# A change to a kernel

A Trainium2 kernel in Tile. Each change is traced through the code before it is run; then its result is given, and at the end why.

## The inputs

From the reference program:

~~~python
kernel_name = 'mk_adj_preln_d2_adj_128_7406d0'
~~~

The reference program's inputs, by name, type and shape:

~~~text
x: float32 [16, 1024, 128]
adj: float32 [16, 1024, 1024]
nodemask: int32 [16, 1024]
L0_gnn_Wq: float32 [128, 128]
L0_gnn_bq: float32 [128]
L0_gnn_Wk: float32 [128, 128]
L0_gnn_bk: float32 [128]
L0_gnn_Wv: float32 [128, 128]
L0_gnn_bv: float32 [128]
L0_gnn_Wo: float32 [128, 128]
L0_gnn_bo: float32 [128]
L1_gnn_Wr1: float32 [128, 128]
L1_gnn_Wx1: float32 [128, 128]
L1_gnn_b1: float32 [128]
L1_gnn_g1: float32 [128]
L1_gnn_be1: float32 [128]
L1_gnn_Wr2: float32 [128, 128]
L1_gnn_Wx2: float32 [128, 128]
L1_gnn_b2: float32 [128]
L1_gnn_g2: float32 [128]
L1_gnn_be2: float32 [128]
L1_gnn_Wr3: float32 [128, 128]
L1_gnn_Wx3: float32 [128, 128]
L1_gnn_b3: float32 [128]
L1_gnn_g3: float32 [128]
L1_gnn_be3: float32 [128]
L1_gnn_Wl: float32 [384, 128]
L1_gnn_bl: float32 [128]
~~~

## The kernel

This version passes the check below. Parts that the changes do not touch are left out, as marked.

~~~python
import math
from contextlib import ExitStack
from functools import partial
import concourse.bass as bass
import concourse.tile as tile
from concourse import mybir
from concourse.masks import make_identity, make_upper_triangular
from concourse._compat import with_exitstack
F32 = mybir.dt.float32
BF = mybir.dt.bfloat16
F16 = mybir.dt.float16
U8 = mybir.dt.uint8
I32 = mybir.dt.int32
# ... lines 14 to 16 left out
PSUM = bass.MemoryType.PSUM
DRAM = bass.MemoryType.DRAM
P = 128
LN_EPS = 1e-5
# ... lines 21 to 27 left out
def swept(ctx: ExitStack, tc: tile.TileContext, t: dict, out: bass.AP, flag: bass.AP):
    nc = tc.nc
    x, adj, nodemask = t["x"], t["adj"], t["nodemask"]
    B, N, D = x.shape
    H = 8
    HD = D // H
    NB = N // P
    HB = NB // 2
    HN = N // 2
    const = ctx.enter_context(tc.tile_pool(name="const", bufs=1))
    dram = ctx.enter_context(tc.tile_pool(name="dram", bufs=1, space=DRAM))
# ... lines 39 to 41 left out
    aT_d = [[dram.tile([P, NB, HN], F32, name=f"aT_d{b}_{c}") for c in range(2)] for b in range(B)]
    ident = const.tile([P, P], F32, name="ident")
    make_identity(nc, ident)
    ident_bf = const.tile([P, P], BF, name="ident_bf")
    nc.vector.tensor_copy(ident_bf, ident)
    ones = const.tile([P, P], F32, name="ones")
    nc.vector.memset(ones, 1.0)
    ln_eps = const.tile([P, 1], F32, name="ln_eps")
    nc.vector.memset(ln_eps, LN_EPS)
    def bcast_vec(where, name):
        v = where.tile([P, D], F32, name=f"bc_{name}")
        nc.sync.dma_start(v, t[name].partition_broadcast(P))
        return v
    def mid(ap, n):
        return ap.unsqueeze(1).to_broadcast([P, n, ap.shape[-1]])
    def last(ap, d):
        return ap.unsqueeze(2).to_broadcast([P, ap.shape[-1], d])
# ... lines 59 to 77 stand in the diff
            ps_tile.rearrange("p k d -> p (k d)"), ones3, pieces.unsqueeze(1).to_broadcast([3, n, D]),
            start=True, stop=False,
        )
    mr_d = [dram.tile([P, NB, N], BF, name=f"mr_d{b}") for b in range(B)]
    kill = const.tile([P, B, NB], F32, name="kill")
    mf = const.tile([P, B * NB], F32, name="mf")
    shared = ctx.enter_context(tc.tile_pool(name="shared", bufs=1))
    def edges(L, b, c, queue, where):
        turn = ((L * B + b) * 2 + c) % 4
        aT = where.tile([P, NB, HN], F32, name=f"aT_{L}_{b}_{c}", tag=f"aT{turn}", bufs=1)
        queue.dma_start(aT, aT_d[b][c])
        mrs = []
        for h in range(2):
            mr = shared.tile([P, HB, HN], BF, name=f"mr_{L}_{b}_{c}_{h}", tag="mr", bufs=4)
            queue.dma_start(mr, mr_d[b][:, h * HB : (h + 1) * HB, c * HN : (c + 1) * HN])
            mrs.append(mr)
        return aT, mrs
    def masks(aT, mrs):
        def piece(h, j):
            part = aT[:, h * HB + j : h * HB + j + 2, :].rearrange("p j n -> p (j n)")
            nc.vector.scalar_tensor_tensor(
                part, mrs[h][:, j : j + 2, :].rearrange("p j n -> p (j n)"), 0.0, part, ALU.is_equal, ALU.mult
            )
        return [partial(piece, h, j) for h in range(2) for j in range(0, HB, 2)]
    mf2 = const.tile([P, B * NB], F32, name="mf2")
    bn_eps = const.tile([P, 1], F32, name="bn_eps")
    nc.vector.memset(bn_eps, BN_EPS)
    norms = const.tile([P, 3, 2], F32, name="norms")
    minus_half = const.tile([P, NB], F32, name="minus_half")
    nc.vector.memset(minus_half, -0.5)
    ps_s = ctx.enter_context(tc.tile_pool(name="ps_s", bufs=2, space=PSUM))
    ps_o = ctx.enter_context(tc.tile_pool(name="ps_o", bufs=1, space=PSUM))
    ps_m = ctx.enter_context(tc.tile_pool(name="ps_m", bufs=1, space=PSUM))
    ps_d = ctx.enter_context(tc.tile_pool(name="ps_d", bufs=1, space=PSUM))
    ahead = {}
    def first_part(p1):
        pool = p1.enter_context(tc.tile_pool(name="p1", bufs=2))
        one = p1.enter_context(tc.tile_pool(name="p1one", bufs=1))
# ... lines 116 to 145 stand in the diff
        own = one.tile([P, 2], F32, name="own")
        nc.vector.tensor_reduce(
            own,
            ident.rearrange("p (j g d) -> p g j d", g=2, d=HD),
            AX.XY,
            ALU.add,
# ... lines 152 to 187 stand in the diff
                        dst[:, j, :], src[:, j, :], AF.Relu, bias=rs[:, 1, j : j + 1], scale=rs[:, 0, j : j + 1]
                    )
        def prepare(b):
# ... lines 191 to 223 stand in the diff
                    nc.tensor.matmul(
                        pv[:, i, :], hT[:, n : n + P], wts["Wv"], start=False, stop=(i == HB - 1)
                    )
                yield "evict"
# ... lines 228 to 240 stand in the diff
                yield from what(1)
            yield "half 0"
            qTs.append(pool.tile([P, 2, HN], F32, name=f"qT_{b}_1", tag="qT"))
            yield True
            yield from query(1)
        def conclude(b, c, acc, xt):
            yield False
            cx = small.tile([P, HB, H, HD], F32, name=f"cx_{b}_{c}", tag="cx", bufs=1)
            oTs = []
            for g in range(2):
                oT = small.tile([P, HN], F32, name=f"oT_{b}_{c}_{g}", tag="oT", bufs=2)
                nc.scalar.copy(oT, acc[g])
                oTs.append(oT)
            for g in range(2):
                yield True
                on = ps_m.tile([P, HB, 4, 32], F32, name=f"on_{b}_{c}_{g}", tag="m")
                for i in range(HB):
                    nc.tensor.transpose(
                        on[:, i, :, :].rearrange("p h d -> p (h d)"), oTs[g][:, i * P : (i + 1) * P], ident
                    )
                yield "evict by VectorE"
                rd = small.tile([P, HB, 4], F32, name=f"rd_{b}_{c}_{g}", tag="rd", bufs=2)
                nc.vector.reciprocal(rd.unsqueeze(3), on[:, :, :, HD : HD + 1])
# ... lines 264 to 284 left out
            part = xt[:, c * HB : (c + 1) * HB, :]
# ... lines 286 to 291 left out
        def begin_sage():
# ... lines 293 to 298 left out
            for i in range(2):
                ys.append(shared.tile([P, NB, D + 1], F32, name=f"y_{i}", tag="xin", bufs=3))
# ... lines 301 to 303 left out
            for what in (incoming_first, given):
                for c in range(2):
                    yield True
                    yield from what(0, 0, c, hT, "y")
        ready = {}
        beside = []
        def take_on(steps, at):
            beside.insert(at, [steps, next(steps)])
        def go_on_with(*kinds):
            for steps in beside[::-1] if kinds == ("first",) else beside:
                if steps[1] in kinds:
                    steps[1] = next(steps[0], None)
                    if steps[1] is None:
                        beside.remove(steps)
                    return
        def attention():
            late = None
            def values(acc, v1, m, g, es, ws):
                for j in range(4):
                    nc.tensor.matmul(
                        acc[g][32 * j : 32 * j + 32, :], v1[:, m, 2 * j + g, :],
                        ws[j // 2][:, j % 2, :], start=(m == 0), stop=False,
                    )
                for j in range(4):
                    nc.tensor.matmul(
# ... lines 329 to 345 stand in the diff
                b, c, m = turns[i]
                a = tiles.pop(i)
                pa = ps_m.tile([P, 512], F32, name=f"pa_{b}_{c}_{m}", tag="m")
                for k in range(HB):
                    nc.tensor.transpose(pa[:, k * P : (k + 1) * P], a[:, k, :], ident)
                yield
                aT = pool.tile([P, 1, HN], F32, name=f"aT_{b}_{c}_{m}", tag="aT", bufs=3)
                nc.scalar.copy(aT[:, 0, :], pa)
                nc.sync.dma_start(aT_d[b][c][:, m, :], aT[:, 0, :])
                nomask = pool.tile([P, 4, HN], BF, name=f"nomask_{b}_{c}_{m}", tag="nomask", bufs=3)
                nc.scalar.activation(
                    nomask[:, 0, :], aT[:, 0, :], AF.Relu, bias=1.0, scale=-1e38, accum_out=zeros[:, i : i + 1]
                )
                for r in range(1, 4):
# ... lines 360 to 375 stand in the diff
                    if c == 0:
                        xt, qTs, kT, v1 = ready.pop(b)
                    acc = [ps_o.tile([P, HN], F32, name=f"acc_{b}_{c}_{g}", tag=f"acc{g}") for g in range(2)]
                    if c == 0 and b + 1 < B:
                        take_on(prepare(b + 1), len(beside))
                    if c == 1 and b + 1 == B:
                        take_on(begin_sage(), len(beside))
                if c == 1 and m == HB + 1:
                    load_x(b + 2)
                load(i + 3)
                aT, nomask = tiles.pop(i)
                for g in range(2):
                    scs = [
                        ps_s.tile([P, 2, HN], F32, name=f"sc_{b}_{c}_{m}_{g}_{q}", tag="sc")
                        for q in range(2)
                    ]
                    for j in range(4):
                        for r in range(4):
                            rows, to = slice(32 * r, 32 * r + 32), 32 * ((r + j) % 4)
# ... lines 395 to 398 left out
                    for j in range(4):
                        rows = slice(32 * j, 32 * j + 32)
                        nc.tensor.matmul(
                            scs[j // 2][:, j % 2, :], kT[rows, mm], qTs[c][rows, g, :],
                            start=False, stop=True, tile_position=(32 * j, 0),
                        )
                    go_on_with(f"half {c}")
                    if g == 0:
                        go_on_with("first")
                        turning = turn_over(i + 2)
                        next(turning, None)
                    else:
# ... lines 411 to 416 stand in the diff
                        nc.scalar.activation(e, scs[q], AF.Exp, scale=1.0 / math.sqrt(HD))
                        es.append(e)
                    go_on_with("evict by VectorE")
                    for q in range(2):
                        w = pool.tile([P, 2, HN], F32, name=f"w_{b}_{c}_{m}_{g}_{q}", tag="w", bufs=4)
                        nc.vector.tensor_tensor(w, es[q], aT.to_broadcast([P, 2, HN]), ALU.mult)
                        ws.append(w)
                    late = (acc, v1, m, g, es, ws)
                    if m == 0 and g == 0 and i > 0:
                        take_on(conclude(*done), 1 if c == 0 else 0)
                        go_on_with(False)
                    go_on_with("evict")
                    if g == 0:
                        next(turning, None)
                    go_on_with(False)
                    yield
                done = (b, c, acc, xt)
            values(*late)
            assert not beside
            ready["last"] = conclude(*done)
        upto = one.tile([P, P], BF, name="upto")
        make_upper_triangular(nc, upto, 1.0, diag=True)
        beyond = one.tile([P, P], BF, name="beyond")
        make_upper_triangular(nc, beyond, 1.0, diag=False)
        one_bf = one.tile([P, 1], BF, name="one_bf")
        nc.vector.memset(one_bf, 1.0)
        changed = one.tile([P, NB * B], F32, name="changed")
        MAGIC = 1.5 * 2.0**23
        def each(ap):
            return ap.unsqueeze(1).to_broadcast([P, B, P])
        def each_half(ap):
            return ap.unsqueeze(1).to_broadcast([P, B // 2, P])
        def dilation():
            rks = [shared.tile([P, B // 2, N + 2], BF, name=f"rk{i}", tag=f"aT{i}") for i in range(2)]
            for rk in rks:
                nc.gpsimd.memset(rk[:, :, 0:2], 0)
            def rk(b, lo, hi):
                return rks[b // (B // 2)][:, b % (B // 2), lo:hi]
            blocks = {}
            def open_block(k):
                left = small.tile([P, B], F32, name=f"left_{k}", tag="left", bufs=2)
                right = signs[:, k, 1, :]
                if k == 0:
                    nc.vector.memset(left, 0.0)
                if k == NB - 1:
# ... lines 462 to 473 stand in the diff
                if n1 < N:
                    nc.scalar.activation(
                        rk(b, 2 + n1, N + 2), ad[:, n1:], AF.Sign, accum_out=blocks[k][1][:, b : b + 1]
                    )
            def fetch_removed(k, b):
                if k > 0:
                    gl = shared.tile([P, N], BF, name=f"gl_{k}_{b}", tag="gl", bufs=2)
                    nc.sync.dma_start(gl[:, : k * P], mr_d[b][:, k, : k * P])
                    blocks[k][3][b] = gl
            def survive(k, b):
                if k > 0:
                    part = rk(b, 2, 2 + k * P)
                    nc.vector.scalar_tensor_tensor(
                        part, part, 0.0, blocks[k][3].pop(b)[:, : k * P], ALU.add, ALU.is_gt,
                        accum_out=blocks[k][0][:, b : b + 1],
                    )
            def last_two(k):
                for b in (B - 2, B - 1):
# ... lines 492 to 500 stand in the diff
                n0 = k * P
                n1 = n0 + P
                left, right = blocks[k][:2]
                dgs = [rks[i][:, :, 2 + n0 : 2 + n1] for i in range(2)]
                halves = [slice(0, B // 2), slice(B // 2, B)]
                up = shared.tile([P, B, P], BF, name=f"up_{k}", tag="mr", bufs=4)
                go_on = shared.tile([P, B, P], BF, name=f"go_on_{k}", tag="mr", bufs=4)
                nc.gpsimd.memset(go_on, 1.0)
                nc.gpsimd.memset(go_on[:, :, 0:1], 0.0)
                for dg, hb in zip(dgs, halves):
                    nc.vector.tensor_tensor(up[:, hb, :], dg, each_half(upto), ALU.mult)
                next(late, None)
                yield 1.3, 1
                w = shared.tile([P, B, P], F16, name=f"w_{k}", tag="mr", bufs=4)
                pd = None
                for hb in halves:
# ... lines 517 to 522 left out
                    next(late, None)
# ... lines 524 to 526 left out
                valid = shared.tile([P, B, P], BF, name=f"valid_{k}", tag="mr", bufs=4)
                cs = small.tile([P, 6, B], F32, name=f"cs_{k}", tag="cs", bufs=2)
                total, most, half, onw, last1, prev = (cs[:, i, :] for i in range(6))
# ... lines 530 to 555 left out
                final = shared.tile([P, B, P], BF, name=f"final_{k}", tag="mr", bufs=4)
# ... lines 557 to 560 left out
                hit = shared.tile([P, B, P], BF, name=f"hit_{k}", tag="mr", bufs=4)
# ... lines 562 to 567 left out
                for r in range(ROUNDS):
# ... lines 569 to 573 left out
                    else:
                        if r - 1 in full:
                            rest = gone[:, B : 2 * B]
# ... lines 577 to 687 left out
        def beside_attention():
# ... lines 689 to 693 left out
            for i, _ in enumerate(attention()):
# ... lines 695 to 704 left out
                if i + 2 >= n_att:
                    pieces = masks(*ahead[0])
# ... lines 707 to 711 left out
        def judge():
# ... lines 713 to 733 left out
    def bank(name, tag):
        where, tag = banks[tag]
        return where.tile([P, 512], F32, name=name, tag=tag)
    places = [("Wr1", "Wx1", "Wr2", "Wx2"), ("Wr3", "Wx3", "Wl0", "Wl1"), ("Wl2", "bl")]
    wts = {}
    def load_weights(i):
        w4 = shared.tile([P, 4, D], F32, name=f"weights_{i}", tag="gl" if i < 2 else "gm", bufs=2)
        for j, name in enumerate(places[i]):
            wts[name] = w4[:, j, :]
            if name == "bl":
                nc.gpsimd.dma_start(wts[name], t["L1_gnn_bl"].partition_broadcast(P))
            elif name[:2] == "Wl":
                l = int(name[2])
                nc.gpsimd.dma_start(wts[name], t["L1_gnn_Wl"][l * P : (l + 1) * P, :])
            else:
                nc.gpsimd.dma_start(wts[name], t[f"L1_gnn_{name}"])
    ys = []
    def sums_so_far(L, b):
        if L == 2:
            return outs[b // 4][:, b % 4]
        prev = shared.tile([P, NB, D], F32, name=f"acc_{L}_{b}", tag="s", bufs=2)
        nc.gpsimd.dma_start(prev, x1_d[b] if L == 0 else acc_d[0][b])
        return prev
    def add_bias(b, prev):
# ... lines 758 to 766 stand in the diff
            n = (c * HB + i) * P
            nc.tensor.matmul(py[:, i, :], hT[:, n : n + P], wts[f"Wl{L}"], start=True, stop=True)
        yield
        k0 = c * HB
        n = HB // 2 if L == 2 and c == 1 else HB
        for i in range(n):
            k = k0 + i
            nc.vector.scalar_tensor_tensor(
                prev[:, k, :], py[:, i, :], mf2[:, b * NB + k : b * NB + k + 1], prev[:, k, :],
                ALU.mult, ALU.add,
            )
        if n < HB:
            tmp = late["pool"].tile([P, HB, D], F32, name=f"tmp_{b}", tag="mine")
            for i in range(n, HB):
                k = b * NB + k0 + i
                nc.scalar.mul(tmp[:, i, :], py[:, i, :], mf2[:, k : k + 1])
            nc.vector.tensor_tensor(prev[:, k0 + n :, :], prev[:, k0 + n :, :], tmp[:, n:, :], ALU.add)
        if L == 2:
            nc.sync.dma_start(
                out[b, c * HN : (c + 1) * HN].rearrange("(k p) d -> p k d", p=P), prev[:, k0 : k0 + HB, :]
            )
        elif c == 1:
            nc.gpsimd.dma_start(acc_d[L][b], prev)
    def whole(steps):
        for _ in steps:
# ... lines 792 to 797 left out
    def incoming_first(L, b, c, hT, tag="n"):
        pt = bank(f"ht_{b}_{c}", tag)
# ... lines 800 to 809 left out
    def given(L, b, c, hT, tag="n"):
# ... lines 811 to 816 left out
    def nodes(L, b, c, hT, aT):
        y = ys[b % 2]
        k0 = b * NB + c * HB
        width = D + 1 if L == 0 else D
        own = bank(f"own_{L}_{b}_{c}", "o").rearrange("p (k d) -> p k d", d=D)
# ... lines 822 to 826 left out
        def evict():
# ... lines 828 to 869 left out
        pt = bank(f"pt_{L}_{b}_{c}", "t")
# ... lines 871 to 874 left out
        nc.vector.bn_stats(late["stats"][:, 2 * b + c, :], pt)
        yield "end"
    turns = [(L, b, c) for L in range(3) for b in range(B) for c in range(2)]
    def fetch(i):
        if i < len(turns) and i not in ahead:
            ahead[i] = edges(*turns[i], nc.sync, shared if i % 4 < 3 else late["pool"])
    def go(steps, *names):
        for name in names:
            assert next(steps) == name
    late = {}
    hTs = []
    def move_in():
        late["pool"] = ctx.enter_context(tc.tile_pool(name="p2", bufs=2))
        fetch(3)
        for b in range(B):
            hTs.append(late["pool"].tile([P, N], F32, name=f"hT{b}", bufs=1))
        late["small"] = ctx.enter_context(tc.tile_pool(name="p2small", bufs=3))
        load_weights(2)
        for i in range(3):
            nc.gpsimd.dma_start(norms[:, i, 0:1], t[f"L1_gnn_g{i + 1}"].rearrange("(d o) -> d o", o=1))
            nc.gpsimd.dma_start(norms[:, i, 1:2], t[f"L1_gnn_be{i + 1}"].rearrange("(d o) -> d o", o=1))
        late["rdeg"] = late["small"].tile([P, B * NB], F32, name="rdeg", bufs=1)
# ... lines 897 to 907 stand in the diff
        for L in range(3):
            if L > 0:
                new_stats(L)
                hT = shared.tile([P, N], F32, name=f"h_{L}_0", tag="ad", bufs=2)
                for c in range(2):
                    incoming(L, 0, c, hT, affine)
                for c in range(2):
                    whole(given(L, 0, c, hT))
            before = None
            for b in range(B):
                more = b + 1 < B
                if more:
                    hTn = shared.tile([P, N], F32, name=f"h_{L}_{b + 1}", tag="ad", bufs=2)
                prev = sums_so_far(L - 1, b) if L > 0 else None
                for c in range(2):
                    i = (L * B + b) * 2 + c
                    for n in range(i, i + 4 if late else i + 3):
                        fetch(n)
                    beside = [nothing] * 3
                    if c == 0 and more:
                        beside[0] = partial(incoming, L, b + 1, 0, hTn, affine)
                        beside[1] = partial(incoming, L, b + 1, 1, hTn, affine)
                        beside[2] = lambda: whole(given(L, b + 1, 0, hTn))
                    if c == 1 and more:
                        beside[0] = lambda: whole(given(L, b + 1, 1, hTn))
                    parts = []
                    if c == 1 and L > 0:
                        parts = [output_part(L - 1, b, h, hT, prev, "y" if more or h == 0 else "o") for h in range(2)]
# ... lines 936 to 941 stand in the diff
                    this = nodes(L, b, c, hT, ahead.pop(i)[0])
                    go(this, "own")
                    if before:
                        go(before, "scaled")
                    beside[0]()
                    if i < 4:
                        next(last_rows, None)
                    go(this, "sums")
                    if i < 4:
# ... lines 951 to 956 stand in the diff
                    pieces[1]()
                    if before:
                        go(before, "result")
                    beside[1]()
                    go(this, "sums")
                    if i < 4:
# ... lines 963 to 968 stand in the diff
                    pieces[3]()
                    if before:
                        go(before, "end")
                    go(this, "sums")
                    if i < 4:
                        next(last_rows, None)
# ... lines 975 to 982 stand in the diff
                        judge()
                        p1.close()
                        move_in()
                        new_stats(0)
                        go(this, "mine")
                    before = this
                if L == 0:
                    fetch_h0(b + 2)
                if more:
                    hT = hTn
            go(before, "scaled", "norm", "result", "transposed", "end")
            for part in parts:
                next(part)
            mv = late["small"].tile([P, 2], F32, name=f"mv{L}", tag="mv", bufs=2)
            nc.vector.bn_aggr(mv, late["stats"])
            affine = late["small"].tile([P, 2], F32, name=f"affine{L}", tag="affine", bufs=2)
            nc.scalar.activation(mv[:, 1:2], mv[:, 1:2], AF.Sqrt, bias=bn_eps)
            nc.vector.reciprocal(mv[:, 1:2], mv[:, 1:2])
            nc.vector.tensor_tensor(affine[:, 0:1], norms[:, L, 0:1], mv[:, 1:2], ALU.mult)
            nc.vector.tensor_tensor(mv[:, 0:1], mv[:, 0:1], affine[:, 0:1], ALU.mult)
            nc.vector.tensor_tensor(affine[:, 1:2], norms[:, L, 1:2], mv[:, 0:1], ALU.subtract)
            for part in parts:
# ... lines 1005 to 1014 left out
                hs[b] = shared.tile([P, N], F32, name=f"h_3_{b}", tag="ad", bufs=2)
# ... lines 1016 to 1019 left out
        for b in range(B):
            hT = hs.pop(b)
            prev = sums_so_far(2, b)
# ... lines 1023 to 1031 left out
def walked(ctx: ExitStack, tc: tile.TileContext, t: dict, out: bass.AP):
    nc = tc.nc
    x, adj, nodemask = t["x"], t["adj"], t["nodemask"]
    B, N, D = x.shape
    H = 8
    HD = D // H
    NB = N // P
    HB = NB // 2
    HN = N // 2
    NTRI = tri(NB)
    const = ctx.enter_context(tc.tile_pool(name="g_const", bufs=1))
# ... lines 1043 to 1047 left out
    ident = const.tile([P, P], F32, name="ident")
# ... lines 1049 to 1066 left out
    kill = const.tile([B, N], BF, name="kill")
    mf = const.tile([P, B * NB], F32, name="mf")
    with ExitStack() as p1:
        pool = p1.enter_context(tc.tile_pool(name="g_p1", bufs=2))
        one = p1.enter_context(tc.tile_pool(name="g_p1one", bufs=1))
        small = p1.enter_context(tc.tile_pool(name="g_p1small", bufs=4))
        ps_s = p1.enter_context(tc.tile_pool(name="g_ps_s", bufs=2, space=PSUM))
        ps_t = p1.enter_context(tc.tile_pool(name="g_ps_t", bufs=1, space=PSUM))
        ps_o = p1.enter_context(tc.tile_pool(name="g_ps_o", bufs=1, space=PSUM))
        ps_m = p1.enter_context(tc.tile_pool(name="g_ps_m", bufs=1, space=PSUM))
# ... lines 1077 to 1079 left out
        nr_i = small.tile([B * NB, P], I32, name="nr_i", bufs=1)
        nc.sync.dma_start(nr_i, nodemask.rearrange("b (k p) -> (b k) p", p=P))
        nr_f = small.tile([B * NB, P], F32, name="nr_f", bufs=1)
        nc.vector.tensor_copy(nr_f, nr_i)
        mps = ps_m.tile([P, 512], F32, name="mps", tag="m")
        nc.tensor.transpose(mps[:, : B * NB], nr_f, ident[: B * NB, : B * NB])
        nc.vector.tensor_copy(mf, mps[:, : B * NB])
        wts = {}
        for name in ("Wq", "Wk", "Wv", "Wo"):
            raw = small.tile([P, D], F32, name=f"raw_{name}", tag="cx", bufs=2)
            nc.sync.dma_start(raw, t[f"L0_gnn_{name}"])
            wps = ps_m.tile([P, 512], F32, name=f"wps_{name}", tag="m")
            nc.tensor.transpose(wps[:, :D], raw, ident)
            wts[name] = one.tile([P, D], F32, name=name)
            nc.vector.tensor_copy(wts[name], wps[:, :D])
        bq = one.tile([P, 1], F32, name="bq")
# ... lines 1096 to 1098 left out
        own = one.tile([P, H], F32, name="own")
# ... lines 1100 to 1102 left out
        v1 = one.tile([P, NB, H, 32], F32, name="v1")
        nc.vector.memset(v1, 0.0)
        nc.vector.memset(v1[:, :, :, HD : HD + 1], 1.0)
        def layer_norm_relu(dst, src, name):
            st = small.tile([P, 3, NB], F32, name=f"st_{name}", tag="lnst", bufs=2)
            nc.vector.tensor_reduce(st[:, 0, :], src, AX.X, ALU.add)
            nc.vector.tensor_scalar(st[:, 0, :], st[:, 0, :], 1.0 / D, None, ALU.mult)
            nc.vector.tensor_tensor(dst, src, last(st[:, 0, :], D), ALU.subtract)
            sq = pool.tile([P, NB, D], F32, name=f"sq_{name}", tag="s", bufs=3)
            nc.gpsimd.tensor_tensor(sq, dst, dst, ALU.mult)
            nc.vector.tensor_reduce(st[:, 1, :], sq, AX.X, ALU.add)
            nc.scalar.activation(st[:, 2, :], st[:, 1, :], AF.Sqrt, bias=ln_eps, scale=1.0 / D)
            nc.vector.reciprocal(st[:, 1, :], st[:, 2, :])
            nc.vector.scalar_tensor_tensor(
                dst, dst, 0.0, last(st[:, 1, :], D), ALU.max, ALU.mult
            )
        def attention():
            for b in range(B):
                xt = pool.tile([P, NB, D], F32, name=f"xt_{b}", tag="xin")
# ... lines 1122 to 1126 left out
                for c in range(2):
                    pt = ps_m.tile([P, 512], F32, name=f"pt_{b}_{c}", tag="m")
# ... lines 1129 to 1132 left out
                qT = one.tile([P, N], F32, name=f"qT_{b}", tag="qT")
                kT = one.tile([P, N], F32, name=f"kT_{b}", tag="kT")
                for dst, w, v in ((qT, wts["Wq"], bq), (kT, wts["Wk"], bk)):
                    for c in range(2):
                        pq = ps_m.tile([P, 512], F32, name=f"pq_{b}_{c}", tag="m")
# ... lines 1138 to 1144 left out
                for c in range(2):
                    pv = ps_m.tile([P, 512], F32, name=f"pv_{b}_{c}", tag="m")
# ... lines 1147 to 1159 left out
                for k in range(NB):
                    at = pool.tile([P, N], F32, name=f"at_{b}_{k}", tag="at")
# ... lines 1162 to 1170 left out
                    for hh in range(H):
# ... lines 1172 to 1190 left out
                        pt = ps_t.tile([P, NB, P], F32, name=f"pw_{b}_{k}_{hh}", tag="pw")
# ... lines 1192 to 1228 left out
        def dilation():
            dg = one.tile([B, P, P + 2], U8, name="dg")
            nc.vector.memset(dg, 0)
            for k in range(NB):
                n0 = k * P
                n1 = n0 + P
                rk = one.tile([P, B, N + 1], U8, name=f"rk_{k}", tag="rk")
# ... lines 1236 to 1239 left out
                for b in range(B):
                    ad = pool.tile([P, N], F32, name=f"ad_{k}_{b}", tag="rows", bufs=3)
# ... lines 1242 to 1250 left out
                    if n1 < N:
                        nc.vector.tensor_scalar(
                            rk[:, b, 1 + n1 :], ad[:, n1:], 0.0, None, ALU.is_gt, ALU.add,
                            accum_out=cnt[:, 1, b : b + 1],
# ... lines 1255 to 1328 left out
        for i, _ in enumerate(attention()):
# ... lines 1330 to 1332 left out
        for _ in todo:
            pass
    const = ctx.enter_context(tc.tile_pool(name="g_const2", bufs=1))
    wts = {}
    for name in ("Wr1", "Wx1", "Wr2", "Wx2", "Wr3", "Wx3"):
        wts[name] = const.tile([P, D], F32, name=name)
# ... lines 1339 to 1348 left out
    mf2 = const.tile([P, B * NB], F32, name="mf2")
    nc.vector.tensor_tensor(mf2, mf, mf, ALU.mult)
    pool = ctx.enter_context(tc.tile_pool(name="g_p2", bufs=2))
    small = ctx.enter_context(tc.tile_pool(name="g_p2small", bufs=3))
    ps = ctx.enter_context(tc.tile_pool(name="g_p2ps", bufs=1, space=PSUM))
    hs = [None] * B
    def dilated(b, c):
        aT = pool.tile([P, NB, HN], F32, name=f"aT0_{b}_{c}", tag="aT", bufs=3)
        for i in range(c * HB, (c + 1) * HB):
            ad = pool.tile([P, N], F32, name=f"adj_{b}_{i}", tag="ad", bufs=3)
            nc.sync.dma_start(ad, adj[b, i * P : (i + 1) * P, :])
            n1 = (i + 1) * P
# ... lines 1361 to 1375 left out
            pt = ps.tile([P, NB, P], F32, name=f"pt_{b}_{i}", tag="t")
# ... lines 1377 to 1382 left out
    def transposed(h, name):
        hT = pool.tile([P, N], F32, name=f"hT_{name}", tag="hT")
        for c in range(2):
            pt = ps.tile([P, 512], F32, name=f"phT_{name}_{c}", tag="m")
# ... lines 1387 to 1390 left out
    def output_part(L, b, hT):
        prev = pool.tile([P, NB, D], F32, name=f"acc_{L}_{b}", tag="acc")
        nc.sync.dma_start(prev, x1_d[b] if L == 0 else acc_d[L - 1][b])
        cols = slice(b * NB, (b + 1) * NB)
        if L == 0:
            tb = pool.tile([P, NB, D], F32, name=f"tb_{b}", tag="h0in")
            nc.gpsimd.tensor_tensor(tb, mid(bl_bc, NB), last(mf[:, cols], D), ALU.mult)
            nc.gpsimd.tensor_tensor(prev, prev, tb, ALU.add)
        for c in range(2):
# ... lines 1400 to 1404 left out
            k0 = b * NB + c * HB
            nc.vector.tensor_tensor(yt, py, last(mf2[:, k0 : k0 + HB], D), ALU.mult)
            part = prev[:, c * HB : (c + 1) * HB, :]
# ... lines 1408 to 1419 left out
    for L in range(3):
        wr, wx, bias = wts[f"Wr{L + 1}"], wts[f"Wx{L + 1}"], vec[f"b{L + 1}"]
        psum_m = ps.tile([P, HB * D], F32, name=f"psum_m{L}", tag="stat")
        for b in range(B):
# ... lines 1424 to 1454 left out
            for c in range(2):
# ... lines 1456 to 1461 left out
                k0 = b * NB + c * HB
# ... lines 1463 to 1534 left out
~~~

## The check

Each version is built for the chip and then run in the instruction-level simulator with its race detector on. The run must end, and the outputs must be finite and agree with the reference within bounds. A version can fail by a data race, a semaphore race, a deadlock, NaN or inf, wrong values, a read of memory that it has not written, or a refusal by the build. The simulator fills memory that was never written with NaN and refuses most reads of bytes that still belong to an earlier tile. Tile gives a tile its slot at its first write; tiles of one tag take their slots in the order in which the code first writes them, while other ready work may be reordered; a deadlock over slots is found when the kernel is built.

## Change 1, to the kernel above

~~~diff
--- before.py
+++ after.py
@@ -59,19 +59,21 @@
     ones3 = const.tile([3, P], BF, name="ones3")
     nc.vector.memset(ones3, 1.0)
     names = ["L0_gnn_bv", "L0_gnn_bo"] + [f"L1_gnn_b{i + 1}" for i in range(3)]
-    n = len(names)
-    bias3 = const.tile([3, n, D], BF, name="bias3")
-    with tc.tile_pool(name="setup", bufs=1) as where:
-        vecs = where.tile([1, 2, n, D], F32, name="vecs")
+    bias3 = const.tile([3, len(names), D], BF, name="bias3")
+    def biases():
+        n = len(names)
+        vecs = [shared.tile([1, n, D], F32, name=f"vecs{i}", tag="mr", bufs=4) for i in range(2)]
         for i, name in enumerate(names):
-            nc.sync.dma_start(vecs[:, 0, i, :], t[name].rearrange("(o d) -> o d", o=1))
-        pieces = where.tile([1, 3, n, D], BF, name="pieces")
+            nc.gpsimd.dma_start(vecs[0][:, i, :], t[name].rearrange("(o d) -> o d", o=1))
+        yield
+        pieces = shared.tile([1, 3, n, D], BF, name="pieces", tag="mr", bufs=4)
         for i in range(3):
-            nc.vector.tensor_copy(pieces[:, i], vecs[:, i % 2])
+            nc.vector.tensor_copy(pieces[:, i], vecs[i % 2])
             if i < 2:
-                nc.vector.tensor_tensor(vecs[:, 1 - i], vecs[:, i], pieces[:, i], ALU.subtract)
+                nc.vector.tensor_tensor(vecs[1 - i], vecs[i], pieces[:, i], ALU.subtract)
         for i in range(3):
-            nc.sync.dma_start(bias3[i : i + 1], pieces[:, i])
+            nc.gpsimd.dma_start(bias3[i : i + 1], pieces[:, i])
+        yield
     def start_with(ps_tile, pieces):
         n = ps_tile.shape[1]
         nc.tensor.matmul(
@@ -116,30 +118,30 @@
         small = p1.enter_context(tc.tile_pool(name="p1small", bufs=4))
         xts = {}
         def load_x(b):
-            if b < B:
+            if b < B and b not in xts:
                 xts[b] = shared.tile([P, NB, D], F32, name=f"xt_{b}", tag="xin", bufs=3)
                 nc.sync.dma_start(xts[b], x[b].rearrange("(k p) d -> p k d", p=P))
+        turns = [(b, c, m) for b in range(B) for c in range(2) for m in range(NB)]
+        tiles = {}
+        def load(i, queue=nc.sync):
+            if i >= len(turns):
+                return
+            b, c, m = turns[i]
+            a = pool.tile([P, HB, P], F32, name=f"a_{b}_{c}_{m}", tag="a", bufs=3)
+            queue.dma_start(
+                a, adj[b, c * HN : (c + 1) * HN, m * P : (m + 1) * P].rearrange("(k p) m -> p k m", p=P)
+            )
+            tiles[i] = a
         load_x(0)
-        nr_i = pool.tile([B * NB, P], I32, name="nr_i", tag="qT")
-        nc.sync.dma_start(nr_i, nodemask.rearrange("b (k p) -> (b k) p", p=P))
-        nr_f = pool.tile([B * NB, P], F32, name="nr_f", tag="qT")
-        nc.vector.tensor_copy(nr_f, nr_i)
-        mps = ps_m.tile([P, 512], F32, name="mps", tag="m")
-        nc.tensor.transpose(mps[:, : B * NB], nr_f, ident[: B * NB, : B * NB])
-        nc.vector.tensor_copy(mf, mps[:, : B * NB])
-        nc.vector.tensor_tensor(mf2, mf, mf, ALU.mult)
-        nc.vector.tensor_scalar(
-            kill.rearrange("p b k -> p (b k)"), mf, 0.0, -1e5, ALU.is_equal, ALU.mult
-        )
+        for i in range(3):
+            load(i, nc.scalar)
+        bias_pieces = biases()
+        next(bias_pieces)
         names = ("Wk", "Wv", "Wq", "Wo")
         raw = pool.tile([P, 4, D], F32, name="raw", tag="kT")
         for i, name in enumerate(names):
             nc.sync.dma_start(raw[:, i, :], t[f"L0_gnn_{name}"])
-        wps = ps_m.tile([P, 4, D], F32, name="wps", tag="m")
-        for i in range(4):
-            nc.tensor.transpose(wps[:, i, :], raw[:, i, :], ident)
         attn_w = one.tile([P, 4, D], F32, name="attn_w")
-        nc.vector.tensor_copy(attn_w, wps)
         wts = {name: attn_w[:, i, :] for i, name in enumerate(names)}
         bk = one.tile([P, 1], F32, name="bk")
         nc.sync.dma_start(bk, t["L0_gnn_bk"].rearrange("(d o) -> d o", o=1))
@@ -152,36 +154,58 @@
         )
         bq = one.tile([P, 3], F32, name="bq")
         nc.sync.dma_start(bq[:, 2:3], t["L0_gnn_bq"].rearrange("(d o) -> d o", o=1))
-        nc.vector.tensor_tensor(bq[:, 0:2], own, bq[:, 2:3].to_broadcast([P, 2]), ALU.mult)
+        nr_i = pool.tile([B * NB, P], I32, name="nr_i", tag="qT")
+        nc.sync.dma_start(nr_i, nodemask.rearrange("b (k p) -> (b k) p", p=P))
+        def turn_weights():
+            wps = ps_d.tile([P, 4, D], F32, name="wps", tag="d")
+            for i in range(4):
+                nc.tensor.transpose(wps[:, i, :], raw[:, i, :], ident)
+            yield
+            nc.vector.tensor_copy(attn_w, wps)
+            nc.vector.tensor_tensor(bq[:, 0:2], own, bq[:, 2:3].to_broadcast([P, 2]), ALU.mult)
+            yield
+        def node_masks():
+            nr_f = pool.tile([B * NB, P], F32, name="nr_f", tag="w", bufs=4)
+            nc.vector.tensor_copy(nr_f, nr_i)
+            mps = ps_d.tile([P, 512], F32, name="mps", tag="d")
+            nc.tensor.transpose(mps[:, : B * NB], nr_f, ident[: B * NB, : B * NB])
+            nc.vector.tensor_copy(mf, mps[:, : B * NB])
+            nc.vector.tensor_tensor(mf2, mf, mf, ALU.mult)
+            nc.vector.tensor_scalar(
+                kill.rearrange("p b k -> p (b k)"), mf, 0.0, -1e5, ALU.is_equal, ALU.mult
+            )
         v1_both = shared.tile([P, 2, NB, H, 32], F32, name="v1_both", tag="aT2")
         v1s = [v1_both[:, i] for i in range(2)]
         for v1 in v1s:
-            nc.gpsimd.memset(v1, 0.0)
-            nc.gpsimd.memset(v1[:, :, :, HD : HD + 1], 1.0)
+            nc.vector.memset(v1[:, :, :, HD:], 0.0)
+            nc.vector.memset(v1[:, :, :, HD : HD + 1], 1.0)
         never = one.tile([P, P], BF, name="never")
         nc.vector.tensor_scalar(never, ident, -BIG, None, ALU.mult)
         signs = one.tile([P, NB, 2, B], F32, name="signs")
         zeros = one.tile([P, B * 2 * NB], F32, name="zeros")
+        nothing = one.tile([P, 1], F32, name="nothing")
+        nc.vector.memset(nothing, 0.0)
         eps8 = one.tile([P, 32], F32, name="eps8")
         nc.vector.memset(eps8, 0.0)
         nc.vector.memset(eps8[:, HD : HD + 1], 1e-8)
         rden = one.tile([P, B * 2, HB, H], BF, name="rden")
-        def layer_norm_relu(dst, src, name):
-            st = shared.tile([P, NB, 6], F32, name=f"st_{name}", tag="lnst", bufs=2)
-            mv = shared.tile([P, NB, 2], F32, name=f"mv_{name}", tag="lnmv", bufs=2)
-            for i in range(0, NB, 2):
+        def layer_norm_relu(dst, src, name, lo=0, hi=NB):
+            st = shared.tile([P, NB, 6], F32, name=f"st_{name}_{lo}", tag="lnst", bufs=2)
+            mv = shared.tile([P, NB, 2], F32, name=f"mv_{name}_{lo}", tag="lnmv", bufs=2)
+            for i in range(lo, hi, 2):
                 for j in range(i, i + 2):
                     nc.vector.bn_stats(st[:, j, :], src[:, j, :])
                 for j in range(i, i + 2):
                     nc.vector.bn_aggr(mv[:, j, :], st[:, j, :])
-                if i + 2 < NB:
+                if i + 2 < hi:
                     yield False
-            rs = shared.tile([P, 2, NB], F32, name=f"rs_{name}", tag="lnrs", bufs=2)
-            nc.vector.tensor_scalar(rs[:, 1, :], mv[:, :, 1], LN_EPS, None, ALU.add)
-            nc.gpsimd.tensor_tensor(rs[:, 0, :], rs[:, 1, :], minus_half, ALU.pow)
+            rs = shared.tile([P, 2, NB], F32, name=f"rs_{name}_{lo}", tag="lnrs", bufs=2)
+            n = slice(lo, hi)
+            nc.vector.tensor_scalar(rs[:, 1, n], mv[:, n, 1], LN_EPS, None, ALU.add)
+            nc.gpsimd.tensor_tensor(rs[:, 0, n], rs[:, 1, n], minus_half[:, n], ALU.pow)
             yield False
-            nc.vector.scalar_tensor_tensor(rs[:, 1, :], mv[:, :, 0], -1.0, rs[:, 0, :], ALU.mult, ALU.mult)
-            for i in range(0, NB, 2):
+            nc.vector.scalar_tensor_tensor(rs[:, 1, n], mv[:, n, 0], -1.0, rs[:, 0, n], ALU.mult, ALU.mult)
+            for i in range(lo, hi, 2):
                 yield "first"
                 for j in range(i, i + 2):
                     nc.scalar.activation(
@@ -191,33 +215,31 @@
             yield False
             xt = xts.pop(b)
             h = shared.tile([P, NB, D], F32, name=f"h_{b}", tag="s", bufs=2)
-            yield from layer_norm_relu(h, xt, f"a{b}")
             hT = shared.tile([P, N], F32, name=f"hT_{b}", tag="s", bufs=2)
-            for c in range(2):
-                yield True
-                pt = ps_m.tile([P, 512], F32, name=f"pt_{b}_{c}", tag="m")
+            def turned(c, bank=(ps_m, "m")):
+                pt = bank[0].tile([P, 512], F32, name=f"pt_{b}_{c}", tag=bank[1])
                 for i in range(HB):
                     nc.tensor.transpose(pt[:, i * P : (i + 1) * P], h[:, c * HB + i, :], ident)
                 yield "evict"
                 nc.scalar.copy(hT[:, c * HN : (c + 1) * HN], pt[:, :HN])
             kT = pool.tile([P, N], F32, name=f"kT_{b}", tag="kT")
-            def query(c):
-                pq = ps_m.tile([P, 512], F32, name=f"pq_{b}_{c}", tag="m")
+            def query(c, bank=(ps_m, "m")):
+                pq = bank[0].tile([P, 512], F32, name=f"pq_{b}_{c}", tag=bank[1])
                 nc.tensor.matmul(pq, wts["Wq"], hT[:, c * HN : (c + 1) * HN], start=True, stop=True)
                 yield "evict"
                 for g in range(2):
                     nc.scalar.activation(
                         qTs[c][:, g, :], pq, AF.Identity, bias=bq[:, g : g + 1], scale=own[:, g : g + 1]
                     )
-            def key(c):
+            def key(c, bank=(ps_m, "m")):
                 cc = slice(c * HN, (c + 1) * HN)
-                pk = ps_m.tile([P, 512], F32, name=f"pk_{b}_{c}", tag="m")
+                pk = bank[0].tile([P, 512], F32, name=f"pk_{b}_{c}", tag=bank[1])
                 nc.tensor.matmul(pk, wts["Wk"], hT[:, cc], start=True, stop=True)
                 yield "evict"
                 nc.scalar.activation(kT[:, cc], pk, AF.Identity, bias=bk)
             v1 = v1s[b % 2]
-            def value(c):
-                pv = ps_m.tile([P, HB, D], F32, name=f"pv_{b}_{c}", tag="m")
+            def value(c, bank=(ps_m, "m")):
+                pv = bank[0].tile([P, HB, D], F32, name=f"pv_{b}_{c}", tag=bank[1])
                 start_with(pv, bias3[:, 0, :])
                 for i in range(HB):
                     n = (c * HB + i) * P
@@ -228,13 +250,40 @@
                 nc.scalar.copy(
                     v1[:, c * HB : (c + 1) * HB, :, :HD], pv.rearrange("p k (h d) -> p k h d", d=HD)
                 )
-            for what in (key, value):
+            if b == 0:
+                first = layer_norm_relu(h, xt, "a0", 0, HB)
+                for _ in range(2):
+                    next(first)
+                yield "weights"
+                yield from first
+                yield "weights"
+                yield from turned(0)
+                yield "turn 1"
+                second = layer_norm_relu(h, xt, "a0", HB, NB)
+                for _ in range(2):
+                    next(second)
+                yield from key(0)
+                qTs = [pool.tile([P, 2, HN], F32, name=f"qT_{b}_0", tag="qT")]
+                yield from query(0, (ps_d, "d"))
+                yield "biases"
+                yield from second
+                ready[b] = (xt, qTs, kT, v1)
                 yield True
-                yield from what(0)
-            yield "half 1"
-            qTs = [pool.tile([P, 2, HN], F32, name=f"qT_{b}_0", tag="qT")]
-            yield True
-            yield from query(0)
+                yield from value(0)
+                yield True
+                yield from turned(1)
+            else:
+                yield from layer_norm_relu(h, xt, f"a{b}")
+                for c in range(2):
+                    yield True
+                    yield from turned(c)
+                for what in (key, value):
+                    yield True
+                    yield from what(0)
+                yield "half 1"
+                qTs = [pool.tile([P, 2, HN], F32, name=f"qT_{b}_0", tag="qT")]
+                yield True
+                yield from query(0)
             ready[b] = (xt, qTs, kT, v1)
             for what in (key, value):
                 yield True
@@ -329,17 +378,6 @@
                         acc[g][32 * j : 32 * j + 32, :], eps8,
                         es[j // 2][:, j % 2, :], start=False, stop=(m == NB - 1),
                     )
-            turns = [(b, c, m) for b in range(B) for c in range(2) for m in range(NB)]
-            tiles = {}
-            def load(i):
-                if i >= len(turns):
-                    return
-                b, c, m = turns[i]
-                a = pool.tile([P, HB, P], F32, name=f"a_{b}_{c}_{m}", tag="a", bufs=3)
-                nc.sync.dma_start(
-                    a, adj[b, c * HN : (c + 1) * HN, m * P : (m + 1) * P].rearrange("(k p) m -> p k m", p=P)
-                )
-                tiles[i] = a
             def turn_over(i):
                 if i >= len(turns):
                     return
@@ -360,16 +398,24 @@
                     nc.sync.dma_start(nomask[: P - 32 * r, r, :], nomask[32 * r :, 0, :])
                     nc.sync.dma_start(nomask[P - 32 * r :, r, :], nomask[: 32 * r, 0, :])
                 tiles[i] = (aT, nomask)
-            for i in range(3):
-                load(i)
+            first_turns = [turn_over(i) for i in range(2)]
+            weights = turn_weights()
+            next(first_turns[0])
+            next(first_turns[0], None)
+            rest = prepare(0)
+            for step in rest:
+                if step == "weights":
+                    next(weights)
+                elif step == "turn 1":
+                    for _ in first_turns[1]:
+                        pass
+                elif step == "biases":
+                    next(bias_pieces)
+                elif 0 in ready:
+                    beside.append([rest, step])
+                    break
             load_x(1)
             load_x(2)
-            for i in range(2):
-                for _ in turn_over(i):
-                    pass
-            take_on(prepare(0), 0)
-            while 0 not in ready:
-                go_on_with(True, False, "evict", "first", "half 1")
             for i, (b, c, m) in enumerate(turns):
                 mm = slice(m * P, (m + 1) * P)
                 if m == 0:
@@ -411,6 +457,9 @@
                         go_on_with(True)
                     if late:
                         values(*late)
+                    elif g == 0:
+                        node_masks()
+                        go_on_with(True)
                     es, ws = [], []
                     for q in range(2):
                         e = pool.tile([P, 2, HN], F32, name=f"e_{b}_{c}_{m}_{g}_{q}", tag="e", bufs=4)
@@ -462,12 +511,26 @@
                     nc.vector.memset(right, 0.0)
                 blocks[k] = (left, right, {}, {})
             def fetch(k, b):
+                if k == 0:
+                    blocks[0][2][b] = shared.tile([P, N], F32, name=f"ad_0_{b}", tag="mr", bufs=4)
+                    nc.gpsimd.dma_start(blocks[0][2][b], adj[b, :P, :])
+                    return
                 ad = shared.tile([P, N], F32, name=f"ad_{k}_{b}", tag="ad", bufs=2)
                 nc.sync.dma_start(ad, adj[b, k * P : (k + 1) * P, :])
                 blocks[k][2][b] = ad
             def read(k, b):
                 ad = blocks[k][2].pop(b)
                 n1 = (k + 1) * P
+                if k == 0 and b % 2:
+                    for part, of, count in (
+                        (rk(b, 2, 2 + n1), ad[:, :n1], signs[:, k, 0, b : b + 1]),
+                        (rk(b, 2 + n1, N + 2), ad[:, n1:], blocks[k][1][:, b : b + 1]),
+                    ):
+                        nc.vector.scalar_tensor_tensor(
+                            part, of, 0.0, nothing.to_broadcast([P, of.shape[-1]]), ALU.add, ALU.not_equal,
+                            accum_out=count,
+                        )
+                    return
                 nc.scalar.activation(
                     rk(b, 2, 2 + n1), ad[:, :n1], AF.Sign, accum_out=signs[:, k, 0, b : b + 1]
                 )
@@ -492,9 +555,12 @@
                     survive(k, b)
                     yield
             open_block(0)
+            for b in range(4):
+                fetch(0, b)
             for b in range(B):
-                fetch(0, b)
                 read(0, b)
+                if b + 4 < B:
+                    fetch(0, b + 4)
                 yield 0.3, b % 2
             late = iter(())
             for k in range(NB):
@@ -758,9 +824,12 @@
         if b == 0:
             late["tb"] = shared.tile([P, NB, D], F32, name="tb", tag="xin", bufs=3)
         tb = late["tb"]
-        for k in range(NB):
-            nc.scalar.mul(tb[:, k, :], wts["bl"], mf[:, b * NB + k : b * NB + k + 1])
+        for k0 in (0, HB):
+            for k in range(k0, k0 + HB):
+                nc.scalar.mul(tb[:, k, :], wts["bl"], mf[:, b * NB + k : b * NB + k + 1])
+            yield
         nc.vector.tensor_tensor(prev, prev, tb, ALU.add)
+        yield
     def output_part(L, b, c, hT, prev, tag):
         py = bank(f"py_{L}_{b}_{c}", tag).rearrange("p (k d) -> p k d", d=D)
         for i in range(HB):
@@ -897,11 +966,11 @@
     def new_stats(L):
         late["stats"] = late["small"].tile([P, 2 * B, 6], F32, name=f"stats{L}", tag="stats", bufs=2)
     p1 = ctx.enter_context(ExitStack())
-    attend, judge = first_part(p1)
     affine = None
     with tc.manual_schedule(
         engines={mybir.EngineType.PE, mybir.EngineType.Activation, mybir.EngineType.DVE}
     ):
+        attend, judge = first_part(p1)
         hT, last_rows = attend()
         next(last_rows)
         nothing = lambda: None
@@ -936,6 +1005,7 @@
                         if more:
                             beside[1] = partial(whole, parts[0])
                             beside[2] = partial(whole, parts[1])
+                    biased = add_bias(b, prev) if c == 0 and L == 1 else None
                     pieces = masks(*ahead[i + 1]) if i + 1 < len(turns) else [nothing] * 4
                     if i == 0:
                         next(last_rows)
@@ -951,6 +1021,8 @@
                         next(last_rows, None)
                         if i == 0:
                             next(last_rows)
+                    if biased:
+                        next(biased)
                     pieces[0]()
                     if before:
                         go(before, "norm")
@@ -963,6 +1035,8 @@
                         next(last_rows, None)
                         if i == 0:
                             next(last_rows)
+                    if biased:
+                        next(biased)
                     if before:
                         go(before, "transposed")
                     pieces[2]()
@@ -975,8 +1049,8 @@
                         if i == 0:
                             next(last_rows)
                     beside[2]()
-                    if c == 0 and L == 1:
-                        add_bias(b, prev)
+                    if biased:
+                        next(biased)
                     go(this, "sums")
                     if i == 0:
                         next(last_rows)
~~~

### Trace

1. Hunks in order.
- Biases become a generator: `vecs` and `pieces` move to `shared` tag "mr" (bufs=4), DMAs to gpsimd.
- `first_part`: `turns`, `tiles`, `load` hoisted; the mask and weight setup become `node_masks` and `turn_weights`, both on `ps_d` tag "d"; `nr_i` stays on tag "qT", `nr_f` goes to "w".
- `v1` memsets narrowed to `HD:`; new tile `nothing`; `layer_norm_relu` takes `lo`, `hi`.
- `prepare`: pieces take a `bank`; b = 0 gets its own sequence.
- Attention start: a loop drives `prepare(0)` by step names; inside the loop `elif g == 0: node_masks(); go_on_with(True)` is added.
- Dilation: k = 0 rows go to tag "mr", odd b read on DVE.
- `add_bias` becomes a generator of three steps; `first_part(p1)` moves inside `manual_schedule`.

2. Biases. The first `next` issues five DMAs into `vecs[0]`. The second writes `pieces[:, 0]`, `vecs[1]`, then the rest, then three DMAs into `bias3`. First writes on "mr" go vecs0, pieces, vecs1, three slots of four. Sizes: vecs 5*128*4 = 2560 bytes, pieces 3*5*128*2 = 3840, ad_0_b 1024*4 = 4096 when N = 1024, which equals the old `mr` of 4*512*2 = 4096. No growth. Is `vecs[1]` read before it is written? The copy at i = 1 reads `vecs[1]` after `vecs[1 - i]` was written at i = 0. At i = 2 `vecs[0]` holds the second residual. Closed. The second `next` comes at "biases", ahead of `start_with(pv, bias3[:, 0, :])` in code.

3. `v1`. Columns 16..31 are zeroed and column 16 set to 1. Columns 0..15 come from `value(c)`: `v1[:, c * HB : (c + 1) * HB, :, :HD]`. Does `values` read `v1[:, 0]` earlier? It runs with `late`, which is None at i = 0, g = 0, and `value(0)` evicts at the `go_on_with("evict")` of that same half. The bytes have a writer in code order.

4. `layer_norm_relu` with lo=0, hi=4. The first `next` stops after i = 0 (`i + 2 < hi`), the second after the `pow`. Then "weights" writes wps; `yield from first` issues the Relus; "weights" again copies `attn_w` and `bq`. `turned(0)` writes `pt` on "m" and evicts it. "turn 1" runs both halves of `turn_over(1)` on "m". `key(0)` opens and closes "m". `query(0, (ps_d, "d"))` takes "d" after `wps` was read. Each opener is closed before the next on the same tag. No trouble in the prologue.

5. State at the break. After `yield from second`, `ready[0]` is set and `yield True` follows, so the driver appends `[rest, True]`. The piece behind that True is `value(0)` with its default `bank=(ps_m, "m")`.

6. First trip, i = 0 (b=0, c=0, m=0), g = 0. `take_on(prepare(1), len(beside))` gives beside = [[rest, True], [prepare 1, False]]. `go_on_with("half 0")` and `go_on_with("first")` match nothing. Then
`turning = turn_over(i + 2)` / `next(turning, None)`
takes `pa = ps_m.tile(..., tag="m")` for turn 2 and transposes four blocks into it on PE, stopping at its `yield`. The reader of `pa`, `nc.scalar.copy(aT[:, 0, :], pa)`, has not been issued.

7. Still g = 0: `late` is None, so the new branch runs. `node_masks()` uses "d": pq was evicted in step 4, so mps gets its bank. Then `go_on_with(True)` advances rest into `value(0)`: `pv = bank[0].tile(..., tag=bank[1])`, that is `ps_m`, "m". The pool is `tc.tile_pool(name="ps_m", bufs=1, space=PSUM)`. Its single slot is held by `pa`. So the first matmul into `pv` on PE has to wait for the release of `pa`, that is for the ScalarE copy of `pa`.

8. Where does that copy stand? After the exps, the code runs
`go_on_with("evict")` then `if g == 0: next(turning, None)`.
The first finds rest at "evict" and issues `nc.scalar.copy(v1[...], pv...)`. Only the second issues `nc.scalar.copy(aT[:, 0, :], pa)`. On ScalarE the order is exps, pv copy, pa copy.

9. Could ScalarE take the pa copy first? `attend()` runs inside `tc.manual_schedule(engines={PE, Activation, DVE})`, so these three engines keep the order in which the code writes them. The Trainium skill's PSUM page also says the ScalarE queue is strict FIFO, so nothing changes after the build. The cycle is: pv matmul (PE) waits for the slot of pa, freed by pa copy (ACT); pa copy stands behind pv copy (ACT); pv copy waits for pv matmul. Nothing breaks it.

10. Is the ordinary rhythm the same? For later trips `late` is set, so the added call never runs. `go_on_with(True)` stands in the `else:` branch for g = 1, after `next(turning, None)` at the end of g = 0 has read `pa`, and "evict" follows in that same g = 1 half. There "m" holds one open tile at a time. Only the added call at i = 0, g = 0 opens a second.

11. Could the slot be another? `value` accepts a bank, but `yield from value(0)` passes none. `turn_over` names `ps_m`, "m" directly. Turn 2 exists, since `turns` has B*2*NB entries, and `tiles[2]` was loaded by `load(i, nc.scalar)`. The cycle stands.

12. Remaining places. Tag "qT": nr_i, qT_0_0, then qT_0_1, whose write comes after "half 0", later than `node_masks`, so nr_i is free by code order. Tag "mr" in dilation: ad_0_0..ad_0_3 are fetched first, and `fetch(0, b + 4)` follows `read(0, b)`, four live. The biases' tiles have all their readers issued before.

13. The odd-b `read` computes `(ad + 0) != 0` with counts in `accum_out`, equal to Sign for entries that are 0 or positive; `nothing` is memset beforehand and is the local tile of `first_part`, not the outer lambda. `add_bias` yields twice in its loop and once after the add, matched by three `next(biased)`, the last ahead of the following output part's use of `prev`. Some of its opening lines are left out.

14. Weighing. The one fault found is certain on every schedule that keeps written order on PE and ScalarE: the single "m" slot is requested for `pv` while `pa` is open, and the copy that would free it is queued behind the copy of `pv`. It is met when slots are given out at build, before any value is computed, so it precedes anything numeric. Forecast: the build reports a deadlock over the slot of `ps_m`.

Verdict before the run: it deadlocks (chance of passing: 5 in 100).

### Result

The version deadlocked.

~~~text
DeadlockException: Deadlock detected!
Tile ad_1_2_2903 (needed by I-2904, InstDMACopy from kernel.py::519) is waiting for a slot of tag 'ad' of pool 'shared' (bufs=2); all of that tag's slots are held by ad_1_0_2660, ad_1_1_2772.
Tile xt_3_4099 (needed by I-4100, InstDMACopy from kernel.py::123) is waiting for a slot of tag 'xin' of pool 'shared' (bufs=3); all of that tag's slots are held by xt_0_224, xt_1_382, xt_2_384.
Tile pv_0_0_424 (needed by I-425, InstMatmult from kernel.py::79) is waiting for a slot of tag 'm' of pool 'ps_m' (bufs=1); all of that tag's slots are held by pa_0_0_2_412.
Tile a_0_0_6_779 (needed by I-780, InstDMACopy from kernel.py::131) is waiting for a slot of tag 'a' of pool 'p1' (bufs=3); all of that tag's slots are held by a_0_0_3_388, a_0_0_4_537, a_0_0_5_661.
Tile ad_0_5_479 (needed by I-480, InstDMACopy from kernel.py::516) is waiting for a slot of tag 'mr' of pool 'shared' (bufs=4); all of that tag's slots are held by ad_0_0_465, ad_0_2_469, ad_0_3_471, ad_0_4_475.
If the tiles on a line above must be live at the same time, raise bufs= for their tag or give some of them another tag.
  line 1605, in kernel: with tile.TileContext(nc) as tc:
~~~

## Trying a fix

Steps 7 to 9 found this fault: pv_0_0_424 waits for tag 'm' of 'ps_m' (bufs=1), held by pa_0_0_2_412. The 'ad', 'xin', 'a' and 'mr' lines follow from the stalled engines. The repair gives value(0) the free 'd' bank.

~~~diff
--- before.py
+++ after.py
@@ -270,5 +270,5 @@
                 ready[b] = (xt, qTs, kT, v1)
                 yield True
-                yield from value(0)
+                yield from value(0, (ps_d, "d"))
                 yield True
                 yield from turned(1)
~~~

`node_masks` reads `mps` out before `pv` opens on "d", and `go_on_with("evict")` reads `pv` in the same half, so the `pa` copy no longer stands behind a matmul that needs its slot. `turned(1)` opens "m" only at g = 1, after that copy. `key(1)` and `value(1)` finish by i = 2, before m = 4. The risks are left-out users of "d" in the dilation and a numeric fault that the deadlock hid. Chance of passing: 82 in 100.

The patched version passed the check.

The run confirms that the deadlock is gone and that the outputs agree in the simulator; the patched version was not run on a chip. The patch cures the fault: `pv_0_0` takes the "d" bank after `mps` is read, and no copy is reordered. It gives up no part of the change; `pv_0_0` joins `wps`, `pq_0_0` and `mps`, which already use that slot in turn. `next(turning, None)` could instead finish `pa` before `go_on_with(True)`, which would place the copy of `pa` ahead of the exps. The forecast named users of "d" on left-out lines as a risk, and the run met no fault from them.

## Why change 1 failed

The rule comes from the code (one slot, fixed order) and the message: the first write of a new tile must not wait for a slot whose last use can itself run only after that write. Here the copy of `pa` is that last use, and it stands on ScalarE behind the copy of `pv`, which needs the write. In the earlier kernel `while 0 not in ready` ran this `value(0)` before the loop, after both `turn_over` calls had finished.

The build stops while the instructions are being ordered, so no program exists and nothing reaches a chip.

The trace in hindsight. The forecast was right, and by the real cause; steps 6 to 9 decided it. One remark is found false: step 13 says that some opening lines of `add_bias` are left out, but the diff prints the whole body. The recounted figures hold: 2560, 3840 and 4096 bytes, two stops of the half layer norm, three `next(biased)`. Step 12's claim that the readers of the bias tiles are issued before the dilation fetches leans on the left-out opening of `beside_attention`. No second fault was named, and none showed. The patched version keeps the other changed lines, which settles the slot doubt of step 12.

To carry over. When a generator step is moved into a loop, list the tiles of its tag that are still open at that point. If they fill the tag's slots, check that the last use of the one that must give way does not depend on the new tile's first write, for example through data or through the fixed order of an engine.
